# A change to a kernel

A Trainium2 kernel in raw Bass. Each change is traced through the code before it is run; then its result is given, and at the end why.

## The inputs

From the reference program:

~~~python
kernel_name = 'mk_xattn_ffn_d1_seqx_r4_f8a158'
~~~

The reference program's inputs, by name, type and shape:

~~~text
x: float32 [16, 112, 512]
ctx_2048: float32 [16, 375, 512]
mask_BxS2_bk0: bool [16, 375]
L0_ffn_gate_weight: float32 [64, 512]
L0_ffn_gate_up_proj: float32 [64, 384, 512]
L0_ffn_down_proj: float32 [64, 512, 192]
L0_ffn_similarity: float32 [64, 64]
~~~

## The kernel

This version passes the check below. Parts that the changes do not touch are left out, as marked.

~~~python
from contextlib import ExitStack
import concourse.bass as bass
from concourse import mybir
ALU = mybir.AluOpType
ACT = mybir.ActivationFunctionType
AX = mybir.AxisListType.X
F32 = mybir.dt.float32
F32R = mybir.dt.float32r
BF16 = mybir.dt.bfloat16
I32 = mybir.dt.int32
U32 = mybir.dt.uint32
U8 = mybir.dt.uint8
P = 128
B, T, D = 16, 112, 512
# ... lines 15 to 18 left out
E, TOPK, SELK = 64, 8, 4
# ... lines 20 to 22 left out
TOK = B * T
# ... lines 24 to 32 left out
ENTERS = T * TOPK // P
# ... lines 34 to 37 left out
RANKED = [(nt, m) for n, nt, m in SIZES for _ in range(n)]
# ... lines 39 to 41 left out
for _i, (_n, _nt, _m) in enumerate(SIZES):
    _first += _n
    _next = SIZES[_i + 1][1] * SIZES[_i + 1][2] if _i + 1 < len(SIZES) else 0
    CAP_STEPS.append((_first, _nt * _m - _next))
# ... lines 46 to 57 left out
class At:
    def __init__(self, n):
        self.n = n
        self.par, self.turn = n % 2, n // 2
        self.four, self.turn4 = n % 4, n // 4
    def on(self, ring):
        return self.n % ring
    def nth(self, ring):
        return self.n // ring
    def __sub__(self, lag):
        return At(self.n - lag)
# ... lines 69 to 82 left out
        earlier = sum(1 for v in range(self.slot) if v % ring == self.slot % ring and RANKED[v][0] > t)
# ... lines 84 to 97 left out
def program(nc, x, ctx, ctxT, mask, gwT, w1, w2a, w2b, sim, out):
# ... lines 99 to 101 left out
    with ExitStack() as stack:
# ... lines 103 to 111 left out
        def rstd_tiles(name):
            return {k: early.enter_context(nc.sbuf_tensor(f"rstd_{name}_{k}", [T, 1], F32)) for k in ("var", "log", "rough", "square", "half", "exact")}
# ... lines 114 to 119 left out
        bank = [stack.enter_context(nc.psum_tensor(f"bank{i}", [P, 512], F32)) for i in range(8)]
# ... lines 121 to 131 left out
        turn_of = sb("turn_of", [T, P - T, ENTERS])
        column_is = sb("column_is", [T, ENTERS])
# ... lines 134 to 139 left out
        zeros = sb("zeros", [P, D])
# ... lines 141 to 145 left out
        slot8 = [sb(f"slot8_{i}", [P, ENTERS], I32) for i in range(4)]
        token = [sb(f"token_{i}", [P, ENTERS, LINE], I32) for i in range(4)]
# ... lines 148 to 172 left out
        mask_s = sb1("mask_s", [B, M], U8); masked = sb1("masked", [B, M], BF16); of_batch = sb1("of_batch", [B, B, T], BF16)
        st_a = sb1("st_a", [T, 6]); mv_a = sb1("mv_a", [T, 2]); rstd_a = rstd_tiles("a")
# ... lines 175 to 194 left out
        entry8 = sb1("entry8", [T, 2, TOPK]); last8 = sb1("last8", [T, 2, ENTERS])
        early.close()
        w2h.append(sb("w2h1", [P, 2, D], F32R))
        w2l.append(sb("w2l1", [P, D], F32R))
        w1h.append(sb("w1h1", [P, DK, 2 * F], F32R))
        w1l.append(sb("w1l1", [P, DK, 2 * F], F32R))
# ... lines 201 to 212 left out
        c_norm = sem("c_norm"); c_normed = sem("c_normed"); c_renorm = sem("c_renorm"); xn_s = sem("xn_s"); xn2_s = sem("xn2_s"); c_score = sem("c_score"); c_resid = sem("c_resid")
# ... lines 214 to 217 left out
        exps_sb = sem("exps_sb"); rough_a = sem("rough_a"); rough_c = sem("rough_c")
        tabled = [sem(f"tabled{i}") for i in range(4)]
        plan_ps = sem("plan_ps"); c_plan = sem("c_plan")
        w1_in = [sem(f"w1_in{i}") for i in range(RAW1)]; w2_in = sem2("w2_in")
        list_in = [sem(f"list_in{i}") for i in range(LISTS)]
        gathered = [[sem(f"gathered{i}_{t}") for t in range(3)] for i in range(XGS)]; scattered = sem2("scattered"); cleared_sum = sem("cleared_sum"); merged = sem("merged"); kept = sem("kept")
# ... lines 224 to 226 left out
        hh_s = sem("hh_s"); hl_s = sem("hl_s"); ys_s = sem("ys_s")
        linked = sem("linked"); cleared = sem("cleared"); spacer = sem("spacer")
        NORM, NORMED, SCORE, RESID, RENORM, TOP, PLACE, SLOTS = 1, 1, 1, 2, 1, 2, 1, 1
        def split_wait(eng, s, value):
            wait(eng, s, value)
            if not isinstance(value, int):
                eng.sem_inc(spacer, 1)
        def wait(eng, s, value):
            if not isinstance(value, int) or value > 0:
                eng.wait_ge(s, value)
        class Chain:
            count = 0
            def __init__(self, eng, s, told, n):
                self.eng, self.s, self.told, self.base, self.c = eng, s, told, n * told, 0
            def link(self, ins, tell=False, alone=False):
                if tell:
                    self.c += 1
                    ins.then_inc(self.s, 1)
                    yield
                    if self.c < self.told:
                        (split_wait if alone else wait)(self.eng, self.s, self.base + self.c)
                else:
                    Chain.count += 1
                    mine = Chain.count
                    ins.then_inc(linked, 1)
                    yield
                    self.eng.wait_ge(linked, mine)
            def done(self):
                assert self.c == self.told, (self.c, self.told)
            @staticmethod
            def start_again(eng):
                if Chain.count:
                    eng.wait_ge(linked, Chain.count)
                    eng.sem_clear(linked)
                Chain.count = 0
        def taking_turns(slot, *stages):
            going = []
            batches(slot, *((lag, lambda b, stage=stage: going.append(stage(b))) for lag, stage in stages))
# ... lines 265 to 271 stand in the diff
                b = slot - lag
                if 0 <= b.n < B:
                    stage(b)
        LAST = Unit(STATIC)
        def turned(u, t):
            return bank[3 + (u.tile + t) % 2][:, 0:DK * u.m].rearrange("p (c t) -> p c t", c=DK)
        def y_bank(u, t):
            return bank[5 + (u.tile + t) % 3]
        def freed_before(u, t, ring):
            return u.t0 + t if u.loop else max(u.t0 + t - ring + 1, 0)
        def stage(do, n, *args):
            if 0 <= n < STATIC:
                do(Unit(n), *args)
        def early_stage(do, n, *args):
            if 0 <= n <= STATIC:
                do(Unit(n), *args)
        def overs_of(eng):
            eng.wait_ge(c_plan, PLAN)
            return eng.value_load(prow[0:1, NOVERS:NOVERS + 1], min_val=1, max_val=MAX_OVER - 1)
        def over_loop(eng, late, early):
            overs = overs_of(eng)
            with eng.Fori(0, overs) as g:
                late(Unit(STATIC, g))
                early(Unit(STATIC, g + 1))
            return overs
        block = stack.enter_context(nc.Block())
        @block.sync
        def _(sp):
            CLEAR_AT = [B - 1, B, B + 1]
            def load_x(b):
                wait(sp, c_resid, (b.n - XS) * RESID + 1)
                sp.dma_start(xa[b.on(XS)][:], x[b.n]).then_inc(x_in[b.on(XS)], 16)
            def load_ctxT(b):
                wait(sp, score_ps, b.n - CTXS + 1)
                sp.dma_start(ctxT_s[b.on(CTXS)][:], ctxT[b.n]).then_inc(ctxT_in[b.on(CTXS)], 16)
            def load_ctx(b):
                wait(sp, read_ps, b.n - CTXS + 1)
                sp.dma_start(ctx_s[b.on(CTXS)][:], ctx[b.n]).then_inc(ctx_in[b.on(CTXS)], 16)
# ... lines 310 to 322 left out
            def clear_sum(i):
                sp.dma_start(second[i * P:(i + 1) * P, :], zeros[:, 0:D]).then_inc(cleared_sum, 16)
            def slot(s):
# ... lines 326 to 328 left out
                batches(s, (-3, load_x), (-2, load_ctxT), (-1, load_ctx))
# ... lines 330 to 338 left out
                batches(s, (2, store), (3, store_normed))
            sp.dma_start(mask_s[:], mask[:]).then_inc(mask_in, 16)
            phase1(sp, slot)
# ... lines 342 to 376 left out
            for i in range(4):
                sp.wait_ge(tabled[i], B // 4 * ENTERS * 16)
# ... lines 379 to 400 left out
        def _(pool):
# ... lines 402 to 405 left out
            nc.gpsimd.memset(zeros[:], 0.0).then_inc(const_pool, 1)
# ... lines 407 to 420 left out
            nc.gpsimd.affine_select(out=tri[:], in_=tri[:], compare_op=ALU.is_gt, fill=0.0, base=0,
                                    pattern=[[1, T]], channel_multiplier=-1).then_inc(const_pool, 1)
            nc.gpsimd.affine_select(out=tri_incl[:], in_=tri_incl[:], compare_op=ALU.is_ge, fill=0.0, base=0,
                                    pattern=[[1, E]], channel_multiplier=-1).then_inc(const_pool, 1)
            nc.gpsimd.memset(ones_b[:], 1.0).then_inc(const_pool, 1)
            nc.gpsimd.memset(minus[:], -1.0).then_inc(const_pool, 1)
            nc.gpsimd.memset(ones_f[:], 1.0).then_inc(const_pool, 1)
            nc.gpsimd.iota(col_i[:], [[1, MAX_OVER]], base=0, channel_multiplier=0).then_inc(const_pool, 1)
            nc.gpsimd.iota(row_i[:], [[0, 1]], base=0, channel_multiplier=1).then_inc(const_pool, 1)
            nc.gpsimd.affine_select(out=spread_to[:], in_=spread_to[:], compare_op=ALU.is_ge, fill=0.0, base=T * ENTERS,
                                    pattern=[[-ENTERS, P]], channel_multiplier=1).then_inc(cleared, 1)
            nc.gpsimd.affine_select(out=turn_of[:], in_=turn_of[:], compare_op=ALU.not_equal, fill=1.0, base=0,
                                    pattern=[[-ENTERS, P - T], [-1, ENTERS]], channel_multiplier=1).then_inc(const_pool, 1)
            for i in range(4):
                nc.gpsimd.iota(token[i][:, :, 0], [[1, ENTERS]], base=T * (i - 4) - T * ENTERS,
                               channel_multiplier=ENTERS).then_inc(cleared, 1)
            pool.wait_ge(cleared, 15)
            nc.gpsimd.affine_select(out=spread_to[:], in_=spread_to[:], compare_op=ALU.is_ge, fill=0.0,
                                    base=-T * ENTERS + ENTERS - 1, pattern=[[ENTERS, P]], channel_multiplier=-1
                                    ).then_inc(const_pool, 1)
            for i in range(4):
                nc.gpsimd.iota(token[i][0:T, :, 0], [[0, ENTERS]], base=T * (i - 4), channel_multiplier=1).then_inc(const_pool, 1)
            for p in range(2):
                for i in range(NSENT):
                    nc.gpsimd.memset(key[p][:, E + i:E + i + 1], float(i + 1)).then_inc(const_pool, 1)
            for p in range(2):
                nc.gpsimd.memset(pr[p][:, M:MP], 0.0).then_inc(const_pool, 1)
            for i in range(NSENT):
                nc.gpsimd.memset(key8[:, i:i + 1], float(i + 1)).then_inc(const_pool, 1)
            nc.gpsimd.memset(of_expert[:], 0.0).then_inc(const_pool, 1)
            for i in range(XGS):
                nc.gpsimd.memset(xg[i][:], 0.0).then_inc(const_pool, 1)
            nc.gpsimd.memset(run[0][:], 0.0).then_inc(const_pool, 1)
            def enter(b):
                for i in range(GROUPS):
                    if b.n == i * (FILLED // GROUPS) // T:
                        pool.wait_ge(filled[i], ((FILLED // BLANKS // GROUPS) * 2 + (i == 0)) * 16)
                split_wait(pool, c_slots, (b.n + 1) * SLOTS)
# ... lines 459 to 465 stand in the diff
                pool.wait_ge(x1_out[i], stores * 16)
            pool.wait_ge(cleared_sum, TOK // P * 16)
            pool.wait_ge(c_plan, PLAN_STATIC)
            def gather(u):
                split_wait(pool, list_in[u.on(LISTS)], (u.turn(LISTS) + 1) * 16)
                split_wait(pool, xT_ps, u.tiles_freed(XGS))
                for t in range(u.nt):
                    pool.indirect_dma_start(xg[u.on(XGS)][0:u.m, t, :], None, normed,
                                            bass.IndirectOffsetOnAxis(ap=lists[u.on(LISTS)][0:u.m, t, 0:1], axis=0),
                                            bounds_check=TOK - 1, oob_is_err=False).then_inc(gathered[u.on(XGS)][t], 16)
            def scatter(u):
                split_wait(pool, scattered[u.sums()], u.landed_before())
                for t in range(u.nt):
                    split_wait(pool, ys_s, u.t0 + t + 1)
                    pool.indirect_dma_start((out, second)[u.sums()], bass.IndirectOffsetOnAxis(ap=lists[u.on(LISTS)][0:u.m, t, 0:1], axis=0),
                                            ys[u.on(2)][0:u.m, t, :], None, compute_op=ALU.add, bounds_check=TOK - 1, oob_is_err=False
                                            ).then_inc(scattered[u.sums()], 16)
            pool.wait_ge(const_pool, CONSTS)
            gather(Unit(0))
            gather(Unit(1))
            for r in range(STATIC + 2):
                early_stage(gather, r + 2)
                stage(scatter, r - 2)
            def keep_list(u):
                split_wait(pool, scattered[u.sums()], u.landed_before())
                nc.gpsimd.tensor_copy(over_list[:], lists[u.on(LISTS)][:, 0, 0:1]).then_inc(kept, 1)
                nc.gpsimd.tensor_copy(over_wt[:], lists[u.on(LISTS)][:, 0, 1:2].bitcast(F32)).then_inc(kept, 1)
            def scatter_over(u):
                split_wait(pool, kept, (u.n - STATIC + 1) * KEPT)
                split_wait(pool, ys_s, u.t0 + 1)
                pool.indirect_dma_start(second, bass.IndirectOffsetOnAxis(ap=over_list[:], axis=0),
                                        ys[u.on(2)][0:u.m, 0, :], None, compute_op=ALU.add, bounds_check=TOK - 1, oob_is_err=False
                                        ).then_inc(scattered[u.sums()], 16)
            overs = overs_of(pool)
            with pool.Fori(0, overs) as g:
                keep_list(Unit(STATIC, g))
                gather(Unit(STATIC, g + 1))
# ... lines 503 to 507 left out
        def _(dve):
            v = nc.vector
            def norm(b):
                ch = Chain(dve, c_norm, NORM, b.n)
# ... lines 512 to 515 left out
                yield from ch.link(v.tensor_scalar(rstd_a["var"][:], mv_a[:, 1:2], EPS, None, ALU.add), tell=True)
                ch.done()
            def newton(ch, r):
                yield from ch.link(v.tensor_tensor(r["square"][:], r["rough"][:], r["rough"][:], ALU.mult))
                yield from ch.link(v.tensor_scalar(r["half"][:], r["square"][:], r["var"][:], -0.5, ALU.mult, ALU.mult))
                yield from ch.link(v.scalar_tensor_tensor(r["exact"][:], r["half"][:], 1.5, r["rough"][:], ALU.add, ALU.mult))
            def normed_x(b):
                ch = Chain(dve, c_normed, NORMED, b.n)
                dve.wait_ge(rough_a, (b.n + 1) * 2)
                yield from newton(ch, rstd_a)
                yield from ch.link(v.tensor_scalar(shift_a[:], mv_a[:, 0:1], -1.0, rstd_a["exact"][:], ALU.mult, ALU.mult), tell=True)
                ch.done()
            def norm_and_scale(b):
# ... lines 529 to 537 left out
            def resid(b):
                ch = Chain(dve, c_resid, RESID, b.n)
                dve.wait_ge(probs_sb, b.n + 1)
                yield from ch.link(v.reciprocal(rinv[:], rsum[b.par][:]))
                yield from ch.link(v.tensor_scalar(rval[:], nmax[b.par][:], NEG / 2, rinv[:], ALU.is_lt, ALU.mult))
                dve.wait_ge(read_ps, b.n + 1)
                wait(dve, x1_out[b.on(STORED)], b.nth(STORED) * 16)
                wait(dve, xn2_s, b.n - STORED + 1)
                yield from ch.link(v.scalar_tensor_tensor(x1[b.on(STORED)][:], bank[3][0:T, :], rval[:], xa[b.on(XS)][:], ALU.mult, ALU.add), tell=True, alone=True)
                yield from ch.link(v.bn_stats(st_c[:], x1[b.on(STORED)][:]))
                yield from ch.link(v.bn_aggr(mv_c[:], st_c[:]))
                yield from ch.link(v.tensor_scalar(rstd_c["var"][:], mv_c[:, 1:2], EPS, None, ALU.add), tell=True)
                ch.done()
            def renormed_x(b):
# ... lines 552 to 557 left out
            def top(b):
# ... lines 559 to 573 left out
            def place_entries(b):
                ch = Chain(dve, c_place, PLACE, b.n)
                dve.wait_ge(exps_sb, b.n + 1)
                dve.wait_ge(place_ps, b.n + 1)
                wait(dve, spread_ps, b.n)
                yield from ch.link(v.tensor_tensor(placed[:], bank[6][0:T, 0:E], mk[b.par][:, 1, :], ALU.mult))
                yield from ch.link(v.max(entry8[:, 0, :], placed[:]))
                wide = [T, TOPK, E]
                yield from ch.link(v.tensor_tensor(of_entry[:], placed[:].unsqueeze(1).to_broadcast(wide),
                                                   entry8[:, 0, :].unsqueeze(2).to_broadcast(wide), ALU.is_equal))
                yield from ch.link(v.tensor_tensor(of_entry[:], of_entry[:], eall[b.par][:].unsqueeze(1).to_broadcast(wide), ALU.mult))
                yield from ch.link(v.tensor_reduce(w8[:], of_entry[:], AX, ALU.add))
                yield from ch.link(v.tensor_reduce(s8[:], w8[:], AX, ALU.add))
                yield from ch.link(v.scalar_tensor_tensor(s8c[:], esum[b.par][:], 1e-12, s8[:], ALU.mult, ALU.max))
                yield from ch.link(v.reciprocal(s8i[:], s8c[:]))
                yield from ch.link(v.tensor_scalar(entry8[:, 1, :], w8[:], s8i[:], None, ALU.mult))
                yield from ch.link(v.tensor_scalar(last8[:, 0, :], column_is[:], entry8[:, 0, TOPK - 1:TOPK], None, ALU.mult))
                yield from ch.link(v.tensor_scalar(last8[:, 1, :], column_is[:], entry8[:, 1, TOPK - 1:TOPK], None, ALU.mult), tell=True)
                ch.done()
            def publish(b):
                ch = Chain(dve, c_slots, SLOTS, b.n)
                dve.wait_ge(spread_ps, b.n + 1)
                wait(dve, tabled[b.four], b.turn4 * ENTERS * 16)
                yield from ch.link(v.tensor_scalar(slot8[b.four][:], bank[7][:, 0:ENTERS], -1.0, float(PAD_LIST), ALU.mult, ALU.add))
                yield from ch.link(v.tensor_copy(token[b.four][:, :, 1].bitcast(F32), bank[7][:, ENTERS:2 * ENTERS]))
                yield from ch.link(v.tensor_scalar(token[b.four][:, :, 0], token[b.four][:, :, 0], 4 * T, None, ALU.add), tell=True)
                ch.done()
# ... lines 601 to 624 left out
            def turns(*chains):
                going = list(chains)
                while going:
                    going = [c for c in going if next(c, "ended") != "ended"]
            def remap():
                yield from ch.link(v.tensor_scalar(prim[:], bank[0][0:E, 0:E], 0.0, None, ALU.is_gt))
                yield from ch.link(v.tensor_scalar(pen[:], prim[:], -1.0, NEG, ALU.add, ALU.mult))
                yield from ch.link(v.tensor_tensor(candm[:], sime[:], prim[:], ALU.mult))
                yield from ch.link(v.tensor_tensor(cand[:], candm[:], pen[:], ALU.add))
                yield from ch.link(v.max(best[:], cand[:]))
                yield from ch.link(v.max_index(bidx[:], best[:], cand[:]))
                yield from ch.link(v.tensor_copy(bidxf[:], bidx[:, 0:1]))
                yield from ch.link(v.scalar_tensor_tensor(repl[:], best[:, 0:1], THRESH, rep[:], ALU.is_ge, ALU.mult))
                yield from ch.link(v.tensor_tensor(diff[:], bidxf[:], row[0:E], ALU.subtract))
                yield from ch.link(v.scalar_tensor_tensor(of_expert[:, 2:3], diff[:], repl[:], row[0:E], ALU.mult, ALU.add), tell=True)
            def ranks():
                yield from ch.link(v.tensor_copy(tot[:], bank[0][0:E, 80:81]))
                yield from ch.link(v.scalar_tensor_tensor(all_keys[:], bank[0][0:E, 128:192], float(E), col[0:E, 0:E], ALU.mult, ALU.subtract))
                yield from ch.link(v.tensor_scalar(own_key[:], tot[:], float(E), row[0:E], ALU.mult, ALU.subtract))
                yield from ch.link(v.tensor_scalar(ahead[:], all_keys[:], own_key[:], None, ALU.is_gt))
                yield from ch.link(v.tensor_reduce(rank[:], ahead[:], AX, ALU.add))
                yield from ch.link(v.tensor_scalar(perm[:], col[0:E, 0:E], rank[:], None, ALU.is_equal))
            def replaceable():
                yield from ch.link(v.tensor_copy(cp[:], bank[0][0:E, 64:65]))
                yield from ch.link(v.tensor_copy(of_expert[:, 1:2], bank[0][0:E, 80:81]))
                yield from ch.link(v.tensor_tensor(sec[:], of_expert[:, 1:2], cp[:], ALU.is_gt))
                yield from ch.link(v.tensor_scalar(rep[:], cp[:], 0.0, sec[:], ALU.is_le, ALU.mult))
            def static_rows():
                yield from ch.link(v.tensor_copy(prow[:, 0:2 * E], bank[0][0:1, 256:256 + 2 * E]), tell=True)
            def overs():
                yield from ch.link(v.tensor_copy(of_rank[:], bank[0][0:E, 192:196]))
                yield from ch.link(v.tensor_scalar(over_is[:], over_thr[:], of_rank[:, 1:2], None, ALU.is_lt))
                yield from ch.link(v.tensor_reduce(nover[:], over_is[:], AX, ALU.add))
                yield from ch.link(v.tensor_scalar(nover_b[:], ones_b[0:E, 0:16], nover[:], None, ALU.mult), tell=True)
            def over_rows():
                yield from ch.link(v.tensor_copy(cum[:], bank[0][0:E, 208:209]))
                yield from ch.link(v.tensor_tensor(before_[:], cum[:], nover[:], ALU.subtract))
                yield from ch.link(v.scalar_tensor_tensor(entry[:], of_rank[:, 0:1], float(LIST), cap[:], ALU.mult, ALU.add))
                yield from ch.link(v.tensor_scalar(begun[:], col[0:E, :], before_[:], None, ALU.is_ge))
                yield from ch.link(v.scalar_tensor_tensor(owns[:], col[0:E, :], cum[:], begun[:], ALU.is_lt, ALU.mult))
                yield from ch.link(v.scalar_tensor_tensor(first[:], before_[:], -float(OVER), entry[:], ALU.mult, ALU.add))
                yield from ch.link(v.tensor_scalar(of_rank[:, 3:4], first[:], -float(PAD_LIST), None, ALU.add), tell=True)
            def over_row_values():
                yield from ch.link(v.tensor_scalar(prow[:, NOVERS:NOVERS + 1], bank[0][0:1, 224:225], 1.0, None, ALU.max))
                yield from ch.link(v.tensor_tensor(over_at[:], plan_row[0:1, 384:512], over_row[:], ALU.mult))
                yield from ch.link(v.scalar_tensor_tensor(prow[:, 2 * E:2 * E + MAX_OVER], plan_row[0:1, 0:MAX_OVER], float(PAD_LIST),
                                                          over_at[:], ALU.add, ALU.add))
                yield from ch.link(v.tensor_copy(prow[:, 2 * E + MAX_OVER:2 * E + 2 * MAX_OVER],
# ... lines 673 to 691 stand in the diff
            dve.wait_ge(plan_ps, 3)
            turns(over_rows())
            dve.wait_ge(plan_ps, 4)
            turns(over_row_values())
            ch.done()
            def h_gate(u):
                W = u.rows
                dve.wait_ge(silu_s, u.n * 2 + 1)
                dve.wait_ge(gu_ps, u.n * 3 + 2)
                wait(dve, hh_s, u.n)
                wait(dve, hl_s, u.n)
                v.tensor_tensor(h[:, 0, 0:W], sg[:, 0, 0:W], bank[1][:, 0:W], ALU.mult).then_inc(h_s, 1)
            def h_rest(u):
                W = u.rows
                dve.wait_ge(silu_s, u.n * 2 + 2)
                dve.wait_ge(gu_ps, u.n * 3 + 3)
                v.tensor_tensor(h[0:FR, 1, 0:W], sg[0:FR, 1, 0:W], bank[2][FR:P, 0:W], ALU.mult).then_inc(h_s, 1)
                v.tensor_tensor(h[FR:P, 1, 0:W], sg[0:FR, 1, 0:W], bank[2][FR:P, 0:W], ALU.mult).then_inc(h_s, 1)
            def h_low(u):
                W = u.rows
                dve.wait_ge(h_s, u.n * 3 + 3)
                dve.wait_ge(hh_s, u.n + 1)
                wait(dve, y_ps, u.tiles_freed(2))
                v.tensor_tensor(hl[u.on(2)][:, :, 0:W], h[:, :, 0:W], hh[u.on(2)][:, :, 0:W].bitcast(F32),
                                ALU.subtract).then_inc(hl_s, 1)
            def x_low(u, ts):
                wait(dve, gu_ps, u.units_freed(2) * 3)
                for t in ts:
                    if t < u.nt:
                        dve.wait_ge(xh_s, u.t0 + t + 1)
                        part = slice(t * u.m, (t + 1) * u.m)
                        v.tensor_tensor(xl[u.on(2)][:, :, part], turned(u, t),
                                        xh[u.on(2)][:, :, part].bitcast(F32), ALU.subtract).then_inc(xl_s, 1)
            def w1_low(u):
                dve.wait_ge(w1h_s, u.n + 1)
                wait(dve, gu_ps, u.units_freed(2) * 3)
                v.tensor_tensor(w1l[u.on(2)][:].rearrange("p c f -> p (c f)"), raw1[u.on(RAW1)][:],
                                w1h[u.on(2)][:].rearrange("p c f -> p (c f)").bitcast(F32), ALU.subtract).then_inc(w1l_s, 1)
# ... lines 730 to 756 left out
        def _(act):
            a = nc.scalar
            def copy_pT(b):
                act.wait_ge(pT_ps, b.n + 1)
                wait(act, read_ps, b.n - 1)
                a.copy(pT[b.par][:], bank[2][0:MC, 0:MK * T].rearrange("p (c t) -> p c t", c=MK)).then_inc(pT_sb, 1)
            def copy_xn2T(b):
                act.wait_ge(xn2T_ps, b.n + 1)
                wait(act, logit_ps, b.n - 1)
                a.copy(xn2T[b.par][:], bank[4][:, 0:DK * T].rearrange("p (c t) -> p c t", c=DK)).then_inc(xn2T_sb, 1)
            def exps(b):
                act.wait_ge(c_top, b.n * TOP + 1)
                wait(act, c_place, (b.n - 1) * PLACE)
                a.activation(eall[b.par][:], key[b.par][:, 0:E], ACT.Exp, accum_out=esum[b.par][:]).then_inc(exps_sb, 1)
            def norm_x(b):
                act.wait_ge(c_normed, (b.n + 1) * NORMED)
                wait(act, xnT_ps, b.n - 1)
                a.activation(xn[b.par][:], xa[b.on(XS)][:], ACT.Identity, bias=shift_a[:], scale=rstd_a["exact"][:]).then_inc(xn_s, 1)
            def norm_x1(b):
                act.wait_ge(c_renorm, (b.n + 1) * RENORM)
                wait(act, xn2T_ps, b.n - STORED + 1)
                wait(act, xn2_out[b.on(STORED)], b.nth(STORED) * 16)
                a.activation(xn2[b.on(STORED)][:], x1[b.on(STORED)][:], ACT.Identity, bias=shift_c[:], scale=rstd_c["exact"][:]).then_inc(xn2_s, 1)
            def exp_scores(b):
                act.wait_ge(c_score, (b.n + 1) * SCORE)
                wait(act, c_resid, (b.n - 1) * RESID)
                wait(act, pT_ps, b.n - 1)
                a.activation(pr[b.par][:, 0:M], bank[1][0:T, 0:M], ACT.Exp, bias=nmax[b.par][:],
                             accum_out=rsum[b.par][:]).then_inc(probs_sb, 1)
            def copy_xnT(b):
                act.wait_ge(xnT_ps, b.n + 1)
                wait(act, score_ps, b.n - 1)
                a.activation(xnT[b.par][:], bank[0][:, 0:DK * T].rearrange("p (c t) -> p c t", c=DK), ACT.Copy, scale=SCALE).then_inc(xnT_sb, 1)
            def rough(s, c, links, r):
                def stage(b):
                    act.wait_ge(c, (b.n + 1) * links)
                    a.activation(r["log"][:], r["var"][:], ACT.Ln).then_inc(s, 1)
                    act.wait_ge(s, b.n * 2 + 1)
                    a.activation(r["rough"][:], r["log"][:], ACT.Exp, scale=-0.5).then_inc(s, 1)
                return stage
# ... lines 797 to 804 stand in the diff
                W = u.rows
                act.wait_ge(gu_ps, u.n * 3 + 1)
                wait(act, h_s, u.n * 3)
                a.activation(sg[:, 0, 0:W], bank[0][:, 0:W], ACT.Silu).then_inc(silu_s, 1)
            def silu_rest(u):
                W = u.rows
                act.wait_ge(gu_ps, u.n * 3 + 3)
                a.activation(sg[0:FR, 1, 0:W], bank[2][0:FR, 0:W], ACT.Silu).then_inc(silu_s, 1)
            def h_high(u):
                W = u.rows
                act.wait_ge(h_s, u.n * 3 + 3)
                wait(act, y_ps, u.tiles_freed(2))
                a.copy(hh[u.on(2)][:, :, 0:W], h[:, :, 0:W]).then_inc(hh_s, 1)
            def y_out(u):
                if u.loop:
                    split_wait(act, kept, (u.n - STATIC + 1) * KEPT)
                wait(act, scattered[u.sums()], u.landed_before() if u.loop else u.landed(2))
                for t in range(u.nt):
                    act.wait_ge(y_ps, u.t0 + t + 1)
                    of_row = over_wt[:] if u.loop else lists[u.on(LISTS)][0:u.m, t, 1:2].bitcast(F32)
                    a.activation(ys[u.on(2)][0:u.m, t, :], y_bank(u, t)[0:u.m, :], ACT.Copy, scale=of_row).then_inc(ys_s, 1)
            def x_high(u, ts):
                wait(act, gu_ps, u.units_freed(2) * 3)
                for t in ts:
                    if t < u.nt:
                        act.wait_ge(xT_ps, u.t0 + t + 1)
                        a.copy(xh[u.on(2)][:, :, t * u.m:(t + 1) * u.m], turned(u, t)).then_inc(xh_s, 1)
            def w1_high(u):
                act.wait_ge(w1_in[u.on(RAW1)], (u.turn(RAW1) + 1) * 16 * W1_PARTS)
                wait(act, gu_ps, u.units_freed(2) * 3)
                a.copy(w1h[u.on(2)][:].rearrange("p c f -> p (c f)"), raw1[u.on(RAW1)][:]).then_inc(w1h_s, 1)
            def w2_high(u):
                act.wait_ge(w2_in[u.on(2)], (u.turn(2) + 1) * 32)
                wait(act, y_ps, u.tiles_freed(2))
                b = u.on(2)
                a.copy(w2h[b][:, 0, :], raw2[b][:, 0, :])
                a.copy(w2h[b][0:FR, 1, :], raw2[b][0:FR, 1, :]).then_inc(w2h_s, 1)
            w1_high(Unit(0))
# ... lines 843 to 864 left out
        def _(pe):
            pe.wait_ge(const_pool, 1)
            def turn_probs(b):
# ... lines 868 to 872 left out
            def turn_xn2(b):
# ... lines 874 to 878 left out
            def scores(b):
# ... lines 880 to 890 left out
            def readout(b):
# ... lines 892 to 895 left out
                    mm = pe.matmul(bank[3][0:T, :], pT[b.par][:, c, :], ctx_s[b.on(CTXS)][:, c, :],
                                   start=(c == 0), stop=(c == MK - 1))
                mm.then_inc(read_ps, 1)
            def logits(b):
                pe.wait_ge(xn2T_sb, b.n + 1)
                wait(pe, c_top, b.n * TOP)
                for c in range(DK):
                    mm = pe.matmul(bank[5][0:T, 0:E], xn2T[b.par][:, c, :], gw_s[:, c, :],
                                   start=(c == 0), stop=(c == DK - 1))
                mm.then_inc(logit_ps, 1)
            def places(b):
                pe.wait_ge(c_top, (b.n + 1) * TOP)
                wait(pe, c_place, b.n * PLACE)
                pe.matmul(bank[6][0:T, 0:E], ones_b[0:2, 0:T], list_base[:], start=True, stop=False)
                pe.matmul(bank[6][0:T, 0:E], tri[:], mk[b.par][:, 1, :], start=False, stop=False)
                mm = pe.matmul(bank[6][0:T, 0:E], minus[:], run[b.par][:, 1, :], start=False, stop=True)
                mm.then_inc(place_ps, 1)
            def spread(b):
                pe.wait_ge(c_place, (b.n + 1) * PLACE)
                wait(pe, c_slots, b.n * SLOTS)
                both = bank[7][:, 0:2 * ENTERS].rearrange("p (v k) -> p v k", v=2)
                pe.matmul(both, ident[0:T, :], entry8[:, :, 0:ENTERS], start=True, stop=False)
                pe.matmul(both, spread_to[:], last8[:], start=False, stop=True).then_inc(spread_ps, 1)
            def turn_xn(b):
                pe.wait_ge(xn_s, b.n + 1)
                wait(pe, xnT_sb, b.n)
                for c in range(DK):
                    mm = pe.transpose(bank[0][:, c * T:(c + 1) * T], xn[b.par][:, c * P:(c + 1) * P], ident[0:T, 0:T])
                mm.then_inc(xnT_ps, 1)
            def totals():
                pe.wait_ge(c_top, B * TOP)
                pe.matmul(bank[0][0:E, 0:E], ones_b[0:T, 0:E], run[0][:, 0, :], start=True, stop=True)
                pe.matmul(bank[0][0:E, 64:80], run[0][:, 0, :], ones_b[0:T, 0:16], start=True, stop=True)
                pe.matmul(bank[0][0:E, 80:96], run[0][:, 1, :], ones_b[0:T, 0:16], start=True, stop=True)
                pe.matmul(bank[0][0:E, 128:192], ones_b[0:T, 0:E], run[0][:, 1, :], start=True, stop=True).then_inc(plan_ps, 1)
            def slot(s):
                if s.n == 1:
                    pe.wait_ge(const_pool, CONSTS)
# ... lines 934 to 944 stand in the diff
            pe.matmul(bank[0][0:E, 192:196], perm[:], of_expert[:], start=True, stop=True).then_inc(plan_ps, 1)
            pe.wait_ge(c_plan, 3)
            pe.matmul(bank[0][0:E, 208:224], tri_incl[:], nover_b[:], start=True, stop=True)
            pe.matmul(bank[0][0:1, 224:240], nover_b[:, 0:1], ones_b[0:E, 0:16], start=True, stop=True).then_inc(plan_ps, 1)
            pe.wait_ge(c_plan, 4)
            pe.matmul(bank[1][0:1, 0:128], of_rank[:, 3:4], owns[:], start=True, stop=True)
            pe.matmul(bank[1][0:1, 128:256], of_rank[:, 2:3], owns[:], start=True, stop=True)
            pe.matmul(bank[1][0:1, 384:512], ones_f[:], owns[:], start=True, stop=True).then_inc(plan_ps, 1)
            pe.wait_ge(c_plan, PLAN)
            def turn_rows(u, ts):
                for t in ts:
                    if t < u.nt:
                        pe.wait_ge(gathered[u.on(XGS)][t], (u.turn_of_tile(XGS, t) + 1) * 16)
                        wait(pe, xl_s, freed_before(u, t, 2))
                        for c in range(DK):
                            mm = pe.transpose(turned(u, t)[:, c, :], xg[u.on(XGS)][0:u.m, t, c * P:(c + 1) * P],
                                              ident[0:u.m, 0:u.m])
                        mm.then_inc(xT_ps, 1)
            def gate_up(u, m):
                W = u.rows
                b = u.on(2)
                pe.wait_ge(w1l_s, u.n + 1)
                pe.wait_ge(xl_s, u.t0 + u.nt)
                if m == 0:
                    wait(pe, silu_s, u.n * 2)
                else:
                    wait(pe, h_s, u.n * 3)
                for c in range(DK):
                    wh, wl = w1h[b][:, c, m * P:(m + 1) * P], w1l[b][:, c, m * P:(m + 1) * P]
                    mh, ml = xh[b][:, c, 0:W], xl[b][:, c, 0:W]
                    pe.matmul(bank[m][:, 0:W], wh, mh, start=(c == 0), stop=False)
                    pe.matmul(bank[m][:, 0:W], wh, ml, start=False, stop=False)
                    mm = pe.matmul(bank[m][:, 0:W], wl, mh, start=False, stop=(c == DK - 1))
                mm.then_inc(gu_ps, 1)
            def down(u):
                b = u.on(2)
                pe.wait_ge(hl_s, u.n + 1)
                pe.wait_ge(w2l_s, u.n + 1)
                for t in range(u.nt):
                    wait(pe, ys_s, freed_before(u, t, 3))
                    s = slice(t * u.m, (t + 1) * u.m)
                    o = y_bank(u, t)[0:u.m, :]
                    pe.matmul(o, hh[b][:, 0, s], w2h[b][:, 0, :], start=True, stop=False)
                    pe.matmul(o, hh[b][:, 0, s], w2l[b][:], start=False, stop=False)
# ... lines 989 to 994 stand in the diff
                stage(gate_up, r, 0)
                early_stage(turn_rows, r + 1, (2,))
                stage(gate_up, r, 1)
                stage(gate_up, r, 2)
                stage(down, r - 1)
            down(Unit(STATIC - 1))
            def late(u):
                for m in range(3):
                    gate_up(u, m)
                down(u)
            over_loop(pe, late, lambda u: turn_rows(u, (0,)))
DVE_CONSTS = 13 + len(CAP_STEPS)
CONSTS = 19 + PADS // BLANKS + XGS + 3 * NSENT
# ... lines 1008 to 1014 stand in the diff
    from concourse.bass_utils import run_bass_kernel_spmd
    ctx = np.pad(np.asarray(ctx_2048), ((0, 0), (0, MP - M), (0, 0)))
    ctxT = ctx.transpose(0, 2, 1).reshape(B, DK, P, MP).transpose(0, 2, 1, 3)
    ctx = ctx.reshape(B, MK, MC, D).transpose(0, 2, 1, 3)
    gwT = np.asarray(L0_ffn_gate_weight).T.reshape(DK, P, E).transpose(1, 0, 2)
    gu = np.asarray(L0_ffn_gate_up_proj)
    gate, up = gu[:, :F], gu[:, F:]
    w1 = np.concatenate([gate[:, :P], up[:, :P], gate[:, P:], up[:, P:]], axis=1)
    w1 = w1.transpose(0, 2, 1).reshape(E, DK, P, 2 * F).transpose(0, 2, 1, 3).reshape(E, P, DK * 2 * F)
    w2 = np.asarray(L0_ffn_down_proj).transpose(0, 2, 1)
    data = {
        "in_x": np.asarray(x), "in_ctx": ctx, "in_ctxT": ctxT,
        "in_mask": np.asarray(mask_BxS2_bk0), "in_gwT": gwT, "in_w1": w1,
        "in_w2a": w2[:, :P], "in_w2b": w2[:, P:], "in_sim": np.asarray(L0_ffn_similarity),
    }
    data = {k: np.ascontiguousarray(a) for k, a in data.items()}
    nc = bacc.Bacc("TRN2", target_bir_lowering=False, num_devices=1)
    args = [nc.dram_tensor(k, a.shape, mybir.dt.from_np(a.dtype), kind="ExternalInput").ap() for k, a in data.items()]
    args.append(nc.dram_tensor("out_rows", (TOK, D), F32, kind="ExternalOutput").ap())
    program(nc, *args)
    rows = run_bass_kernel_spmd(nc, [data], core_ids=[0]).results[0]["out_rows"]
    return rows[:TOK].reshape(B, T, D)
~~~

## The check

Each version is built for the chip and then run in the instruction-level simulator with its race detector on. The run must end, and the outputs must be finite and agree with the reference within bounds. A version can fail by a data race, a semaphore race, a deadlock, NaN or inf, wrong values, a read of memory that it has not written, or a refusal by the build. The simulator fills memory that was never written with NaN and refuses most reads of bytes that still belong to an earlier tile.

## Change 1, to the kernel above

~~~diff
--- before.py
+++ after.py
@@ -265,7 +265,7 @@
             while going:
                 going = [chain for chain in going if next(chain, "ended") != "ended"]
         def phase1(eng, body):
-            for n in range(-3, B + 5):
+            for n in range(-3, B + 4):
                 body(At(n))
         def batches(slot, *stages):
             for lag, stage in stages:
@@ -459,7 +459,7 @@
                 for k in range(ENTERS):
                     pool.indirect_dma_start(table, bass.IndirectOffsetOnAxis(ap=slot8[b.four][:, k:k + 1], axis=0),
                                             token[b.four][:, k, :], None).then_inc(tabled[b.four], 16)
-            phase1(pool, lambda s: batches(s, (4, enter)))
+            phase1(pool, lambda s: batches(s, (3, enter)))
             for i in range(STORED):
                 stores = len(range(i, B, STORED))
                 pool.wait_ge(xn2_out[i], stores * 16)
@@ -673,19 +673,26 @@
                                                  plan_row[0:1, MAX_OVER:2 * MAX_OVER]), tell=True)
             def slot(s):
                 Chain.start_again(dve)
-                if s.n == TOTALS_AT + 1:
-                    dve.wait_ge(plan_ps, 1)
-                    turns(place_entries(s - 4), replaceable(), ranks(), remap())
-                else:
-                    taking_turns(s, (4, place_entries), (3, top), (-1, norm_and_scale), (2, renormed_x))
+                taking_turns(s, (2, renormed_x), (3, top), (-1, norm_and_scale))
+                taking_turns(s, (4, publish))
                 taking_turns(s, (0, score))
                 if s.n == 0:
                     constants()
-                taking_turns(s, (1, resid))
-                taking_turns(s, (4, publish))
+                if s.n == TOTALS_AT:
+                    dve.wait_ge(plan_ps, 1)
+                    turns(place_entries(s - 3), replaceable(), ranks(), remap())
+                    return
+                going = []
+                batches(s, (3, lambda b: going.append(place_entries(b))))
+                for chain in going:
+                    for _ in range(AHEAD):
+                        next(chain)
+                batches(s, (1, lambda b: going.append(resid(b))))
+                turns(*going)
             dve.wait_ge(const_pool, 1)
             v.tensor_copy(of_batch[:], ident[0:B, 0:B].unsqueeze(2).to_broadcast([B, B, T])).then_inc(of_batch_s, 1)
             phase1(dve, slot)
+            turns(publish(At(B - 1)))
             dve.wait_ge(plan_ps, 2)
             turns(static_rows())
             turns(overs())
@@ -797,8 +804,8 @@
             nc.scalar.preload_act_table_set("natural_log_exp_and_others")
             act.wait_ge(mask_in, 16)
             a.activation(masked[:], mask_s[:], ACT.Copy, scale=NEG, bias=-NEG).then_inc(masked_s, 1)
-            phase1(act, lambda s: batches(s, (1, copy_pT), (-1, rough(rough_a, c_norm, NORM, rstd_a)), (2, norm_x1),
-                                          (3, exps), (-1, norm_x), (2, copy_xn2T), (0, exp_scores), (-1, copy_xnT),
+            phase1(act, lambda s: batches(s, (1, copy_pT), (2, norm_x1), (-1, rough(rough_a, c_norm, NORM, rstd_a)), (3, exps),
+                                          (2, copy_xn2T), (-1, norm_x), (0, exp_scores), (-1, copy_xnT),
                                           (1, rough(rough_c, c_resid, RESID, rstd_c))))
             nc.scalar.preload_act_table(ACT.Silu)
             def silu_gate(u):
@@ -934,11 +941,12 @@
                 if s.n == 2:
                     pe.wait_ge(const_in, 32)
                     pe.wait_ge(const_dve, DVE_CONSTS)
-                batches(s, (1, turn_probs), (0, scores), (1, readout), (2, turn_xn2), (-1, turn_xn), (2, logits), (3, places))
+                batches(s, (1, turn_probs), (0, scores), (4, spread), (2, turn_xn2), (3, places))
                 if s.n == TOTALS_AT:
                     totals()
-                batches(s, (4, spread))
+                batches(s, (1, readout), (2, logits), (-1, turn_xn))
             phase1(pe, slot)
+            spread(At(B - 1))
             pe.wait_ge(c_plan, 1)
             pe.matmul(bank[0][0:1, 256:256 + E], of_expert[:, 0:1], perm[:], start=True, stop=True)
             pe.matmul(bank[0][0:1, 256 + E:256 + 2 * E], of_expert[:, 2:3], perm[:], start=True, stop=True)
@@ -989,6 +997,9 @@
                     pe.matmul(o, hl[b][:, 0, s], w2h[b][:, 0, :], start=False, stop=False)
                     pe.matmul(o, hh[b][:, 1, s], w2h[b][:, 1, :], start=False, stop=False)
                     pe.matmul(o, hl[b][:, 1, s], w2h[b][:, 1, :], start=False, stop=True).then_inc(y_ps, 1)
+            pe.wait_ge(tabled[(B - 1) % 4], B // 4 * ENTERS * 16)
+            for i in range(WARM):
+                pe.matmul(bank[0][:, 0:256], zeros[:, 0:P], zeros[:, 0:256], start=True, stop=True)
             turn_rows(Unit(0), (0, 1, 2))
             for r in range(STATIC):
                 early_stage(turn_rows, r + 1, (0, 1))
@@ -1008,7 +1019,9 @@
 NOVERS = 2 * E + 2 * MAX_OVER
 KEPT = 2
 PLAN_STATIC, PLAN = 2, 5
+WARM = 8
 TOTALS_AT = B + 2
+AHEAD = 5
 def kernel(x, ctx_2048, mask_BxS2_bk0, L0_ffn_gate_weight, L0_ffn_gate_up_proj, L0_ffn_down_proj, L0_ffn_similarity):
     import numpy as np
     import concourse.bacc as bacc
~~~

### Trace

1. The hunks, in diff order.
   - `phase1`: range end goes from `B + 5` to `B + 4`, for every engine that uses it.
   - Pool: `enter` lag goes from 4 to 3 (`c_slots`, `tabled`, `slot8`, `token`).
   - DVE `slot`: `place_entries` lag goes from 4 to 3, `publish` (4) moves earlier, the totals case moves to `TOTALS_AT` and returns, `AHEAD` links are pre-issued, and `turns(publish(At(B - 1)))` follows the loop (banks 0, 3, 6, 7; `c_place`, `c_slots`, `plan_ps`).
   - ACT: `norm_x1` moves before `rough_a`, and `copy_xn2T` before `norm_x`.
   - PE `slot`: reordered, and `spread(At(B - 1))` follows the loop (bank 7, `spread_ps`).
   - PE before the expert units: a wait on `tabled[3]` and 8 matmuls of `zeros` into bank 0.
   - Constants `WARM = 8`, `AHEAD = 5`.

2. Loop range. With B = 16, `range(-3, B + 4)` gives n = -3..19. `batches` runs a stage when `0 <= b.n < B` with `b = slot - lag`. Lag 3 reaches b = 15 at n = 18. Lag 4 reaches b = 15 at n = 19, which is inside the range. Every lag up to 4 is therefore complete inside the loop, so `enter`, `store` and `store_normed` lose nothing. What the calls after the loop add is taken up in step 7.

3. ACT reorder: can `norm_x1` before `rough_a` block? In DVE slot s, `renormed_x(s-2)`, `top(s-3)` and `norm_and_scale(s+1)` take turns. `normed_x` waits `rough_a`, and ACT reaches that only after `norm_x1(s-2)`, which needs `c_renorm`. The printed `norm` ends in a `tell` link on `var`. Its earlier lines and the body of `renormed_x` are left out, as is `norm_and_scale`, so the exact turn counts cannot be formed. The listed order puts `renormed_x` first. If it is newton's three links plus a shift, the shape of `normed_x`, it issues its last link in round 4. The statistics links (two, then `var`) fill rounds 1 to 3, and the `rough_a` wait comes in round 4 after `renormed_x` has issued. No cycle is shown.

4. PE and DVE orders at a middle trip, s = 8.
   - PE runs turn_probs(7), scores(8), spread(4), turn_xn2(6), places(5), readout(7), logits(6), turn_xn(9).
   - DVE publish(4) waits `spread_ps >= 5`. spread(4) waits `c_place >= 5` (slot 7) and `c_slots >= 4` (publish(3), slot 7). This closes.
   - DVE place_entries(5) waits `exps_sb >= 6`, `place_ps >= 6` and `spread_ps >= 5`. places(5) needs top(5), run earlier in DVE slot 8; exps(5) needs the first tell of top(5). This closes.
   - resid(7) waits `read_ps >= 8`. readout follows places(5), whose `c_place >= 5` came from slot 7. This closes.
   - logits(6) waits `xn2T_sb >= 7`, from copy_xn2T(6), itself behind norm_x1(6) and exps(5). No cycle.

5. `AHEAD = 5`: `place_entries` has 11 links, so five `next` calls cannot exhaust it. Its `entry8` writes wait for `spread_ps >= b.n`, the previous reader's completion. The lead is legal.

6. Totals at s = 18. PE runs spread(14), places(15), then `totals()` with `c_top >= 32`, which top(15) gives earlier in DVE slot 18. DVE then waits `plan_ps >= 1` and interleaves place_entries(15) with the three plan chains. `place_ps >= 16` comes before totals on PE. The early `return` skips resid(17), which is outside B, and the ordinary lag-3 place_entries(15), which the interleaved call has already run. At s = 19 `place_entries` has b = 16, nothing. This part holds.

7. Tail. Does spread(15) run once? At s = 19 PE runs `batches(s, ..., (4, spread), ...)` with b = 15:
   - it waits `c_place >= 16` and `c_slots >= 15`;
   - it writes bank 7 columns 0..13 with two matmuls, and `spread_ps` becomes 16.
   After the loop, `spread(At(B - 1))` is b = 15 again. It waits the same two values, both already met, and writes bank 7 again; `spread_ps` becomes 17. So it runs twice.

8. Is the second write ordered after the DVE reads? DVE at s = 19 runs `taking_turns(s, (4, publish))` with b = 15. It waits `spread_ps >= 16` and reads `bank[7][:, 0:ENTERS]` and `bank[7][:, ENTERS:2 * ENTERS]`. It raises `c_slots` to 16 only on its last link. The second spread waits `c_slots >= 15`, given by publish(14), so nothing holds the PE until publish(15) has read. A PE write and a DVE read of the same bytes in bank 7, all quadrants, are unordered. The Trainium skill's PSUM page says two engines on one bank and quadrant at once is a `PSUM_COLLISION`, and that software must guard it by semaphore. The second matmul pair is issued directly behind the one that releases DVE.

9. The DVE duplicate. `turns(publish(At(B - 1)))` after the loop repeats b = 15. Its waits are `spread_ps >= 16` and `tabled[3] >= 3 * 7 * 16 = 336`, both true already (ENTERS = 112*8/128 = 7). It writes `slot8[3]` and `token[3]` again. Pool enter(15) was released by `c_slots >= 16` after the first publish, and its seven indirect DMAs read `slot8[3]` and `token[3]` on `tabled[3]`, toward 448. The second publish does not wait for 448, so those reads race with its writes. It also adds `4 * T` = 448 to `token[3][:, :, 0]` a second time, so any DMA that reads late would carry wrong token ids.

10. Can the duplicates hang something first? The extra counts (`spread_ps` 17, `c_slots` 17) only exceed what waits ask, and no printed line clears them. `done()` asserts `c == told` per Chain object, and each object counts one tell. No hang and no build refusal follows.

11. Warm matmuls. `pe.wait_ge(c_plan, PLAN)` precedes them, so DVE's plan reads of bank 0 are over; ACT's bank-0 reads ended with `xnT_sb`, waited by the scores path. `zeros` comes from `sb`, is set by a Pool memset, and `const_pool >= CONSTS` is waited at s = 1. 256 fp32 columns fit one bank. The following `gate_up` starts with `start=True` on the same engine. `tabled[3]` reaches 4*7*16 = 448, as the SP wait also asks. These are sound.

12. Weighing. The duplicated spread(15) leaves a PE write to bank 7 unordered with DVE's publish(15) reads on every schedule, and it is met before the DMA race on `slot8[3]`/`token[3]`. Wrong token ids would come later still. The forecast is a data race on bank 7 at the end of phase 1.

Verdict before the run: it fails with a data race (chance of passing: 3 in 100).

### Result

The version failed with a data race.

~~~text
PsumBankConflict: PSUM bank conflict (core 0): DVE READ(bank7) and the earlier PE WRITE(bank7) both use PSUM bank 7, partitions 0-31, and nothing orders them: the earlier instruction is PE instruction #453 and engine DVE is only synchronized with PE instructions through #452.
Prior Instruction I-12351 :  PE Matmult wait:S[c_slots]>=15 out=[dt.float32@bank7_set:[[512, 128], [1, 14]]] in=[dt.float32@entry8_set:[[16, 112], [8, 2], [1, 7]], dt.float32@ident_set:[[128, 112], [1, 128]]] start_tensor_calc=True stop_tensor_calc=False tile_size=(128, 128) tile_position=(0, 0) 
Current Instruction I-7573 : DVE TensorScalarPtr wait:S[tabled3]>=336 out=[dt.int32@slot8_3_set:[[7, 128], [1, 7]]] in=[dt.float32@bank7_set:[[512, 128], [1, 7]], -1, 132096] op0=AluOpType.mult reverse0=False op1=AluOpType.add reverse1=False apply_transpose=False is_tensor_scalar_addr=False is_scalar_tensor_tensor=False is_tensor_tensor_scan=False negate_second_output=False  update:S[linked]++1
~~~

## Trying a fix

Steps 7 and 8 found it: PE #453, released by `c_slots>=15`, opens the repeated spread(15), while publish(15) on DVE, waiting `tabled3>=336`, knows only #452. Ending `phase1` at n = 18 leaves one spread(15) and, for step 9, one publish(15), both after the loop.

~~~diff
--- before.py
+++ after.py
@@ -266,5 +266,5 @@
                 going = [chain for chain in going if next(chain, "ended") != "ended"]
         def phase1(eng, body):
-            for n in range(-3, B + 4):
+            for n in range(-3, B + 3):
                 body(At(n))
         def batches(slot, *stages):
~~~

Lag 3 still reaches batch 15 at n = 18, so `enter`, `top` and `place_entries` stay complete, and `TOTALS_AT` is the last slot. Lag 4 now stops at batch 14, and the calls after the loop supply batch 15 once, giving `spread_ps` and `c_slots` 16. The remaining risk is left-out work on SP that needs n = 19, or a later fault in the warm matmuls that the race hid; both look unlikely. Chance of passing: 88 in 100.

The patched version passed the check.

The run confirms that one spread(15) and one publish(15) suffice and that nothing checked needs n = 19; the patched version was not run on a chip. The patch cures the fault, since the repeated calls are gone rather than fenced. It gives up no part of the change, only the slot n = 19. The calls after `phase1` are the other place to mend. Some of SP's lines are left out, so that its work does not need n = 19 rests on the run and not on the printed code.

## Why change 1 failed

The deciding rule is the code's own handshake: each `spread(b)` must wait for publish(b-1), so a repeated b waits one publish too few. The Trainium skill's PSUM page makes the overlap a fault. Before the change, the single `spread` per b protected the same lines.

A chip is exposed as well: the skill says that hardware does not arbitrate a TensorE write against a VectorE read in one bank and quadrant, raises `PSUM_COLLISION`, and readers mostly get wrong data. Whether the two overlap in time on a chip was not run.

The trace in hindsight. Steps 7 and 8 decided it, and their range arithmetic and wait counts hold.

Step 3 rested on left-out lines of `norm` and `renormed_x`; the later pass settles that the reorder does not deadlock. Step 11's warm matmuls stand in the patched version too. Step 9's second fault, the repeated `publish` rewriting `slot8[3]` and `token[3]` while the Pool DMAs may read them, was not what the failing run reported; the patched version lacks it, since publish(15) now runs only once, after the loop.

To carry over. When a loop bound and stage lags change together with added tail calls, compute which index each lag reaches on the last trip, and check that a tail call does not repeat an index whose wait counts only the previous one.
